# A change to a kernel

A Trainium2 kernel in raw Bass. Each change is traced through the code before it is run; then its result is given, and at the end why.

## The inputs

From the reference program:

~~~python
kernel_name = 'mk_dlrm_tower_d1_rec_r8_5a50c4'
~~~

The reference program's inputs, by name, type and shape:

~~~text
r_dense_features: float32 [2048, 128]
ids: int32 [2048, 26]
tbl_0: float32 [1000, 128]
tbl_1: float32 [12500, 128]
tbl_2: float32 [12500, 128]
tbl_3: float32 [1000, 128]
tbl_4: float32 [1250, 128]
tbl_5: float32 [125000, 128]
tbl_6: float32 [12500, 128]
tbl_7: float32 [1000, 128]
tbl_8: float32 [1250, 128]
tbl_9: float32 [1000, 128]
tbl_10: float32 [12500, 128]
tbl_11: float32 [1000, 128]
tbl_12: float32 [1250, 128]
tbl_13: float32 [1250, 128]
tbl_14: float32 [1250, 128]
tbl_15: float32 [1250, 128]
tbl_16: float32 [12500, 128]
tbl_17: float32 [1000, 128]
tbl_18: float32 [1250, 128]
tbl_19: float32 [12500, 128]
tbl_20: float32 [12500, 128]
tbl_21: float32 [1250, 128]
tbl_22: float32 [1000, 128]
tbl_23: float32 [1250, 128]
tbl_24: float32 [12500, 128]
tbl_25: float32 [1000, 128]
W_top1: float32 [607, 512]
b_top1: float32 [512]
W_top2: float32 [512, 256]
b_top2: float32 [256]
W_top3: float32 [256, 1]
~~~

## The kernel

This version passes the check below.

~~~python
from contextlib import ExitStack
import numpy as np
import concourse.bass as bass
from concourse import mybir
P = 128
TILES = 4
BLK = TILES * P
TABLES = 26
PICKED = [0, 3, 7, 9, 11, 17, 22]
GATHERED = [f for f in range(TABLES) if f not in PICKED]
NPICK = len(PICKED)
NG = len(GATHERED)
NF = TABLES + 1
DENSE = NG
PAIRS = NF * (NF - 1) // 2
PT = 3
PW = PAIRS // PT
ROWS = 1000
RT = 8
RW = ROWS // RT
KEPT = 4
SOON = NPICK - KEPT
RING = 3
WIDE = 2
GROUPS = P // 4
NW = 32
USED = 4 * NW - (NW - NF + 1)
ALU = mybir.AluOpType
ACT = mybir.ActivationFunctionType
F32 = mybir.dt.float32
F32R = mybir.dt.float32r
I32 = mybir.dt.int32
def place_of_feature():
    return [1 + f for f in GATHERED] + [0] + [1 + f for f in PICKED]
def pair_rows():
    feature = place_of_feature()
    rows = []
    for j in range(1, NF):
        for i in range(j):
            a, b = sorted((feature[i], feature[j]))
            rows.append(P + a * NF - a * (a + 1) // 2 + b - a - 1)
    return np.array(rows)
def build(nc, tables, ids_g, ids_p, dense, consts, w_pairs, w_dense, b1, w2, last, y):
    NB = dense.shape[1] // BLK
    H1, H2 = w2.shape
    O1 = H1 // P
    FOURS = [list(range(a, min(a + 4, NG))) for a in range(0, NG, 4)]
    LAST = len(FOURS) - 1
    def tile_fills(t):
        return [("tile", t, n) for n in range(len(FOURS))]
    def picks(*some):
        return [("pick", n) for n in some]
    EARLY = picks(0, 1, 2) + tile_fills(0) + picks(3) + tile_fills(1) + picks(4, 5) + tile_fills(2)
    EARLY += picks(6) + tile_fills(3)
    assert SOON == 3 and KEPT == 4
    FILLS = {what: (n % 4, "dve" if what[0] == "tile" and what[1] > 0 and what[2] % 2 else "act")
             for n, what in enumerate(EARLY)}
    a, b, c, d = [(len(EARLY) + n) % 4 for n in range(4)]
    FILLS |= {("back", 0): (c, "act"), ("back", 1): (d, "dve"), ("back", 2): (c, "act"),
              ("one", 0): (a, "dve"), ("one", 1): (b, "act"), ("one", 2): (d, "dve"),
              ("one", 3): (c, "act"), ("two", 0): (a, "dve"), ("two", 1): (b, "dve"),
              ("two", 2): (d, "dve"), ("two", 3): (c, "dve")}
    ORDER = list(FILLS)
    assert PT == 3 and O1 == 4 and 2 * P == H2
    def left_out(i, what):
        return isinstance(i, int) and i == NB - 1 and what[0] == "pick" and what[1] >= SOON
    def before(i, what, signalled=False):
        return sum(FILLS[x][0] == FILLS[what][0] and not (signalled and x[0] == "pick")
                   and not left_out(i, x) for x in ORDER[:ORDER.index(what)])
    def in_block(bank, signalled=False):
        return sum(FILLS[x][0] == bank and not (signalled and x[0] == "pick") for x in ORDER)
    def ahead(i):
        return isinstance(i, int) and i == -1
    def pick_bank(i, pick):
        return pick - SOON if ahead(i) else FILLS["pick", pick][0]
    def out_count(i, what):
        return i * in_block(FILLS[what][0]) + before(i, what) + 2
    G_TILE = GROUPS // 8
    TURNS = [[list(range(a, a + 4)), list(range(a + 4, min(a + 7, NF)))] for a in range(1, NF, 7)]
    G_TURN = TILES * G_TILE
    G_USES = G_TURN + len(TURNS)
    HOTS = NPICK * RT
    assert G_USES % 2 == 0
    def on(s, n):
        return (n + 1 - s) // 2
    AHEAD = KEPT * RT
    def hot_count(i, n):
        return i * HOTS + n + 1 + AHEAD
    def hot_user(n):
        return max([m for m in range(n) if m % RING == n % RING] or
                   [m - HOTS for m in range(HOTS) if m % RING == n % RING])
    def table_of(pick):
        return (pick + KEPT) % NPICK
    def ids_buffer(i, pick):
        return (pick + ahead(i)) % WIDE
    def ids_count(i, pick):
        w = ids_buffer(i, pick)
        if ahead(i):
            return (pick - SOON) // WIDE + 1
        return KEPT // WIDE + i * len(range(w, NPICK, WIDE)) + pick // WIDE + 1
    with ExitStack() as ctx:
        def sb(name, shape, dt=F32):
            return ctx.enter_context(nc.sbuf_tensor(name, shape, dt))
        def psum(name, shape):
            return ctx.enter_context(nc.psum_tensor(name, shape, F32))
        def sem(name):
            return ctx.enter_context(nc.semaphore(name))
        rows = [sb(f"rows{t}", [P, DENSE + 1, P]) for t in range(TILES)]
        emb = sb("emb", [P, TILES, P * NW])
        emb_f = emb[:, :, :].rearrange("d t (s f) -> d f t s", f=NW)
        emb_q = emb[:, :, :].rearrange("d t (g q f) -> d f q t g", q=4, f=NW)
        hi = [sb(f"hi{f}", [RW, RT, P], F32R) for f in range(NPICK)]
        lo = [sb(f"lo{f}", [RW, RT, P], F32R) for f in range(NPICK)]
        onehot = sb("onehot", [RW, RING, BLK], F32R)
        ids_wide = sb("ids_wide", [P, WIDE, BLK], I32)
        idx = [sb(f"idx{t}", [P, NG], I32) for t in range(TILES)]
        dots = sb("dots", [P, (NF - 1) * P])
        dots_j = dots[:, :].rearrange("p (j g) -> p j g", j=NF - 1)
        raw = [dots[0:RW, s * RT * P:(s + 1) * RT * P].rearrange("p (k d) -> p k d", k=RT)
               for s in range(3)]
        raw += [rows[t][0:RW, a:a + RT, :] for t in (2, 3) for a in (0, RT)]
        h1 = dots[:, 0:O1 * BLK].rearrange("p (o s) -> p o s", o=O1)
        pairs = sb("pairs", [P, 4, PAIRS])
        feats_h2 = sb("feats_h2", [P, PT, BLK])
        feats = feats_h2[0:PW, :, :]
        h2 = feats_h2[:, 0, :].rearrange("p (a n) -> p a n", a=2)
        wd_second = feats_h2[:, 1, 0:H1]
        last_in = feats_h2[:, 2, :]
        zeros = feats_h2[:, 0, :]
        b2_row, w3_row = emb_f[:, NF, 0:2, :], emb_f[:, NF + 1, 0:2, :]
        kept = [emb_f[:, NF + 2 + f, :, :].rearrange("d (a b) s -> d a b s", a=2)
                for f in range(KEPT - 1)] + [emb_f[:, NF:NF + 2, 2:TILES, :]]
        assert KEPT == NW - NF - 1 and TILES == 4
        const = sb("const", [P, P + RT])
        ident = const[:, 0:P]
        row_no = const[0:RW, P:P + RT]
        wp = sb("wp", [PW, PT, H1])
        wd = sb("wd", [P, H1])
        w2_sb = sb("w2_sb", [P, O1, H2])
        b1_sb = sb("b1_sb", [P, O1])
        y_sb = sb("y_sb", [P, 4])
        bank = [psum(f"bank{s}", [P, BLK]) for s in range(4)]
        psG = [psum(f"psG{s}", [P, 8, P]) for s in range(2)]
        const_in = sem("const_in")
        weights_in = sem("weights_in")
        raw_in = [sem(f"raw_in{f}") for f in range(NPICK)]
        hi_done, lo_done = sem("hi_done"), sem("lo_done")
        rows_done = sem("rows_done")
        moved = sem("moved")
        dense_placed = sem("dense_placed")
        zeros_made = sem("zeros_made")
        wd_done = sem("wd_done")
        idx_in = [sem(f"idx_in{t}") for t in range(TILES)]
        wide_in = [sem(f"wide_in{w}") for w in range(WIDE)]
        rows_in = [sem(f"rows_in{t}") for t in range(TILES)]
        dense_in = [sem(f"dense_in{t}") for t in range(TILES)]
        rows_read = [sem(f"rows_read{t}") for t in range(TILES)]
        gather_begun = sem("gather_begun")
        hot_made, hot_free = sem("hot_made"), sem("hot_free")
        bank_full = [sem(f"bank_full{s}") for s in range(4)]
        bank_out = [sem(f"bank_out{s}") for s in range(4)]
        G_full = [sem(f"G_full{s}") for s in range(2)]
        G_out_act = [sem(f"G_out_act{s}") for s in range(2)]
        G_out_dve = [sem(f"G_out_dve{s}") for s in range(2)]
        h2_sum, h2_done = sem("h2_sum"), sem("h2_done")
        y_out = sem("y_out")
        block = ctx.enter_context(nc.Block())
        def drain(eng, name, i, what, copy, *args):
            s, by = FILLS[what]
            if by == name:
                eng.wait_ge(bank_full[s], i * in_block(s, True) + before(i, what, True) + 1)
                copy(*args).then_inc(bank_out[s], 1)
        def drain_tile(eng, name, i, t, copy):
            for n, four in enumerate(FOURS):
                s = FILLS["tile", t, n][0]
                drain(eng, name, i, ("tile", t, n), copy, emb_f[:, four[0]:four[-1] + 1, t, :],
                      bank[s][:, 0:len(four) * P].rearrange("d (f s) -> d f s", s=P))
        def drain_dots(eng, i, t, part, samples, G_out, copy):
            for n in part:
                use = t * G_TILE + n
                s = use % 2
                g = t * GROUPS + 8 * n
                eng.wait_ge(G_full[s], i * on(s, G_USES) + on(s, use + 1))
                for q in samples:
                    end = min(NW * q + NW, USED)
                    last = copy(dots_j[NW * q:end, :, g:g + 8].rearrange("p j g -> p g j"),
                                psG[s][NW * q:end, :, q * (NF - 1):(q + 1) * (NF - 1)])
                last.then_inc(G_out[s], 1)
        def drain_pairs(eng, i, half, G_out, copy):
            for n, banks in enumerate(TURNS):
                use = G_TURN + n
                s = use % 2
                eng.wait_ge(G_full[s], i * on(s, G_USES) + on(s, use + 1))
                for k, j in enumerate(banks[half]):
                    at = j * (j - 1) // 2
                    last = copy(pairs[:, :, at:at + j],
                                psG[s][:, 4 * half + k, :].rearrange("g (q i) -> g q i", q=4)[:, :, 0:j])
                last.then_inc(G_out[s], 1)
        def drain_feats(eng, name, i, copy):
            for k in range(PT):
                s = FILLS["back", k][0]
                drain(eng, name, i, ("back", k), copy, feats[:, k, :], bank[s][0:PW, :])
        def drain_layers(eng, name, i, relu):
            for o in range(O1):
                s = FILLS["one", o][0]
                drain(eng, name, i, ("one", o), relu, h1[:, o, :], bank[s][:, :], b1_sb[:, o:o + 1])
        KEPT_AT = [(3,), (4, 5), (6,)]
        FIRST, SECOND = range(G_TILE - 1), range(G_TILE - 1, G_TILE)
        @block.sync
        def _(sp):
            def load_idx(i, t):
                sp.dma_start(idx[t][:, :], ids_g[bass.ds(i * BLK + t * P, P), :]
                             ).then_inc(idx_in[t], 16)
            def load_dense(i, t):
                sp.dma_start(rows[t][:, DENSE, :], dense[:, bass.ds(i * BLK + t * P, P)]
                             ).then_inc(dense_in[t], 16)
            load_idx(0, 0)
            for f in range(NPICK):
                sp.dma_start(raw[f], tables[PICKED[f]].rearrange("(p k) d -> p k d", k=RT)
                             ).then_inc(raw_in[f], 16)
                if f % 2:
                    load_dense(0, f // 2)
                    load_idx(0, f // 2 + 1)
            load_dense(0, TILES - 1)
            with sp.Fori(0, NB - 1) as i:
                for t in range(TILES):
                    sp.wait_ge(rows_read[t], i + 2)
                    load_idx(i + 1, t)
                    load_dense(i + 1, t)
            sp.wait_ge(y_out, 16 * NB)
        @block.gpsimd
        def _(pool):
            with pool.Fori(0, NB) as i:
                for t in range(TILES):
                    pool.wait_ge(idx_in[t], i * 16 + 16)
                    pool.wait_ge(rows_read[t], i + 1)
                    if t >= 2:
                        pool.wait_ge(lo_done, NPICK)
                    pool.sem_inc(gather_begun, 1)
                    for n in range(NG):
                        pool.indirect_dma_start(
                            rows[t][:, n, :], None, tables[GATHERED[n]],
                            bass.IndirectOffsetOnAxis(idx[t][:, n:n + 1], 0)).then_inc(rows_in[t], 16)
        @block.scalar
        def _(act):
            def copy(out, in_):
                return nc.scalar.copy(out, in_)
            def relu(out, in_, bias):
                return nc.scalar.activation(out, in_, ACT.Relu, bias=bias)
            def load_wide(i, pick):
                f, block = table_of(pick), i + (pick >= SOON)
                act.dma_start(ids_wide[:, ids_buffer(i, pick), :],
                              ids_p[f:f + 1, bass.ds(block * BLK, BLK)].to_broadcast([P, BLK])
                              ).then_inc(wide_in[ids_buffer(i, pick)], 16)
            def next_ids(i, pick, last=False):
                act.wait_ge(hot_made, hot_count(i, (pick + 1) * RT - 1))
                if ahead(i) and pick + WIDE >= NPICK:
                    load_wide(0, pick + WIDE - NPICK)
                elif pick + WIDE < (SOON if last else NPICK):
                    load_wide(i, pick + WIDE)
                elif not last:
                    load_wide(i + 1, pick % WIDE)
            def drain_pick(i, pick):
                act.wait_ge(hot_free, hot_count(i, (pick + 1) * RT - 1) + RING)
                s = pick_bank(i, pick)
                if pick < SOON:
                    copy(emb_f[:, DENSE + 1 + table_of(pick), :, :],
                         bank[s][:, :].rearrange("d (t s) -> d t s", t=TILES)
                         ).then_inc(bank_out[s], 1)
                else:
                    copy(kept[pick - SOON], bank[s][:, :].rearrange("d (a b s) -> d a b s", a=2, b=2)
                         ).then_inc(bank_out[s], 1)
            def place_dense(i, t):
                act.wait_ge(dense_in[t], i * 16 + 16)
                copy(emb_f[:, DENSE, t, :], rows[t][:, DENSE, :]).then_inc(dense_placed, 1)
            def move_kept(i):
                for pick in range(SOON, NPICK):
                    s = pick_bank(i, pick)
                    act.wait_ge(bank_out[s], 1 if ahead(i) else out_count(i, ("pick", pick)))
                    copy(emb_f[:, DENSE + 1 + table_of(pick), :, :
                               ].rearrange("d (a b) s -> d a b s", a=2),
                         kept[pick - SOON]).then_inc(moved, 1)
            load_wide(-1, SOON)
            act.dma_start(const[:, :], consts).then_inc(const_in, 16)
            load_wide(-1, SOON + 1)
            for f in range(NPICK):
                act.wait_ge(raw_in[f], 16)
                copy(hi[f][:, :, :], raw[f]).then_inc(hi_done, 1)
            loads = [[(wd[:, :], w_dense[0]), (wd_second, w_dense[1]),
                      (last_in, last.to_broadcast([P, 2 * H2])), (b1_sb[:, :], b1)],
                     [(wp[:, :, :], w_pairs.rearrange("(k p) n -> p k n", p=PW))],
                     [(w2_sb[:, :, :], w2.rearrange("(k p) n -> p k n", p=P))], []]
            for pick in range(SOON, NPICK):
                next_ids(-1, pick)
                drain_pick(-1, pick)
                for out, in_ in loads[pick - SOON]:
                    act.dma_start(out, in_).then_inc(weights_in, 16)
            move_kept(-1)
            act.wait_ge(weights_in, 6 * 16)
            for n, row in enumerate((b2_row, w3_row)):
                copy(row, last_in[:, n * H2:(n + 1) * H2].rearrange("p (t s) -> p t s", t=2)
                     ).then_inc(rows_done, 1)
            def work(i, last=False):
                for pick in range(SOON):
                    next_ids(i, pick, last)
                    drain_pick(i, pick)
                place_dense(i, 0)
                drain_tile(act, "act", i, 0, copy)
                if not last:
                    next_ids(i, SOON)
                for t in range(TILES):
                    drain_dots(act, i, t, FIRST, (0, 1), G_out_act, copy)
                    if t < TILES - 1:
                        if not last:
                            for pick in KEPT_AT[t]:
                                if t >= 1:
                                    next_ids(i, pick)
                                drain_pick(i, pick)
                        place_dense(i, t + 1)
                        drain_tile(act, "act", i, t + 1, copy)
                    drain_dots(act, i, t, SECOND, (0, 1), G_out_act, copy)
                drain_pairs(act, i, 0, G_out_act, copy)
                drain_feats(act, "act", i, copy)
                act.wait_ge(weights_in, 6 * 16)
                drain_layers(act, "act", i, relu)
                if not last:
                    move_kept(i)
                act.wait_ge(h2_done, i * 4 + 4)
                act.dma_start(y[:, bass.ds(i * BLK, BLK)].rearrange("o (p q) -> (o p) q", q=4),
                              y_sb[:, :]).then_inc(y_out, 16)
                act.wait_ge(y_out, i * 16 + 16)
            with act.Fori(0, NB - 1) as i:
                work(i)
            work(NB - 1, last=True)
        @block.vector
        def _(dve):
            def add_bias(out, in_):
                return nc.vector.tensor_tensor(out.rearrange("p (t s) -> p t s", t=2),
                                               in_.rearrange("p (t s) -> p t s", t=2), b2_row, ALU.add)
            def copy(out, in_):
                return nc.vector.tensor_copy(out, in_)
            def relu(out, in_, bias):
                return nc.vector.tensor_scalar(out, in_, bias, 0.0, ALU.add, ALU.max)
            def make_lo(f):
                dve.wait_ge(hi_done, f + 1)
                nc.vector.tensor_tensor(lo[f][:, :, :], raw[f], hi[f][:, :, :].bitcast(F32),
                                        ALU.subtract).then_inc(lo_done, 1)
            def make_hots(i, part):
                for n in part:
                    pick, k = divmod(n, RT)
                    if k == 0:
                        dve.wait_ge(wide_in[ids_buffer(i, pick)], ids_count(i, pick) * 16)
                    dve.wait_ge(hot_free, hot_count(i, hot_user(n)) + RING)
                    nc.vector.tensor_scalar(onehot[:, n % RING, :], ids_wide[0:RW, ids_buffer(i, pick), :],
                                            row_no[:, k:k + 1], None, ALU.is_equal
                                            ).then_inc(hot_made, 1)
            def hots_of(first, last):
                return range(first * RT + RING, (last + 1) * RT)
            def first_hots(pick):
                return range(pick * RT, pick * RT + RING)
            def start_block(i, last=False):
                make_hots(i, hots_of(0, SOON - 1))
                if not last:
                    make_hots(i, range(SOON * RT, (SOON + 1) * RT))
            def work(i, last=False):
                for t in range(TILES):
                    if t == 3 and not last:
                        make_hots(i + 1, first_hots(0))
                    drain_dots(dve, i, t, FIRST, (2, 3), G_out_dve, copy)
                    if t < TILES - 1:
                        if t >= 1 and not last:
                            make_hots(i, hots_of(KEPT_AT[t][0], KEPT_AT[t][-1]))
                        drain_tile(dve, "dve", i, t + 1, copy)
                        if t <= 1 and not last:
                            make_hots(i, first_hots(KEPT_AT[t + 1][0]))
                    drain_dots(dve, i, t, SECOND, (2, 3), G_out_dve, copy)
                drain_pairs(dve, i, 1, G_out_dve, copy)
                drain_feats(dve, "dve", i, copy)
                drain_layers(dve, "dve", i, relu)
                for q in range(4):
                    s = FILLS["two", q][0]
                    drain(dve, "dve", i, ("two", q), add_bias, h2[:, q % 2, :],
                          bank[s][:, 0:H2])
                    dve.wait_ge(bank_out[s], out_count(i, ("two", q)))
                    nc.vector.scalar_tensor_tensor(
                        h2[:, q % 2, :].rearrange("p (t s) -> p t s", t=2),
                        h2[:, q % 2, :].rearrange("p (t s) -> p t s", t=2), 0.0, w3_row,
                        ALU.max, ALU.mult, accum_out=y_sb[:, q:q + 1]).then_inc(h2_done, 1)
            nc.vector.memset(zeros, 0.0).then_inc(zeros_made, 1)
            dve.wait_ge(const_in, 16)
            make_hots(-1, first_hots(SOON))
            make_lo(0)
            for f in range(NPICK):
                if f + 1 < NPICK:
                    make_lo(f + 1)
                i, pick = (-1, SOON + f) if f < KEPT else (0, f - KEPT)
                make_hots(i, range(pick * RT + (RING if f == 0 else 0), (pick + 1) * RT))
            make_hots(0, range(SOON * RT, (SOON + 1) * RT))
            dve.wait_ge(weights_in, 6 * 16)
            nc.vector.tensor_tensor(wd[:, :], wd[:, :], wd_second, ALU.add).then_inc(wd_done, 1)
            with dve.Fori(0, NB - 2) as i:
                work(i)
                start_block(i + 1)
            work(NB - 2)
            start_block(NB - 1, last=True)
            work(NB - 1, last=True)
        @block.tensor
        def _(pe):
            def free_bank(i, *what):
                s = FILLS[what][0]
                pe.wait_ge(bank_out[s], out_count(i, what) - 1)
                return bank[s]
            def copied(i, *what):
                s = FILLS[what][0]
                pe.wait_ge(bank_out[s], out_count(i, what))
            def all_copied(i, *what):
                upto = [x for x in ORDER[:ORDER.index(what) + 1] if not left_out(i, x)]
                for s in range(4):
                    copied(i, *[x for x in upto if FILLS[x][0] == s][-1])
            def filled(last, *what):
                last.then_inc(bank_full[FILLS[what][0]], 1)
            def G_slot(i, use):
                s = use % 2
                pe.wait_ge(G_out_act[s], i * on(s, G_USES) + on(s, use) + 1)
                pe.wait_ge(G_out_dve[s], i * on(s, G_USES) + on(s, use) + 1)
                return s
            def G_copied(i, n):
                for s in range(2):
                    pe.wait_ge(G_out_act[s], i * on(s, G_USES) + on(s, n) + 1)
                    pe.wait_ge(G_out_dve[s], i * on(s, G_USES) + on(s, n) + 1)
            pe.wait_ge(zeros_made, 1)
            for _ in range(5):
                nc.tensor.matmul(bank[3][:, :], zeros[:, 0:P], zeros, start=True, stop=True)
            pe.sem_inc(hot_free, RING)
            for free in (*rows_read, *G_out_act, *G_out_dve):
                pe.sem_inc(free, 1)
            pe.wait_ge(const_in, 16)
            def pick(i, n):
                f = table_of(n)
                pe.wait_ge(lo_done, f + 1)
                out = bank[pick_bank(i, n)] if ahead(i) else free_bank(i, "pick", n)
                for k in range(RT):
                    hot = n * RT + k
                    pe.wait_ge(hot_made, hot_count(i, hot))
                    nc.tensor.matmul(out[:, :], hi[f][:, k, :], onehot[:, hot % RING, :],
                                     start=(k == 0), stop=False)
                    nc.tensor.matmul(out[:, :], lo[f][:, k, :], onehot[:, hot % RING, :],
                                     start=False, stop=(k == RT - 1)).then_inc(hot_free, 1)
            def turn_tile(i, t):
                pe.wait_ge(rows_in[t], i * (16 * NG) + 16 * NG)
                for n, four in enumerate(FOURS):
                    out = free_bank(i, "tile", t, n)
                    for k, f in enumerate(four):
                        last = nc.tensor.transpose(out[:, k * P:(k + 1) * P], rows[t][:, f, :], ident)
                    filled(last, "tile", t, n)
            def products(i, t, part):
                for n in part:
                    s = G_slot(i, t * G_TILE + n)
                    for k in range(8):
                        at = 4 * (8 * n + k) * NW
                        group = emb[:, t, at:at + 4 * NW]
                        last = nc.tensor.matmul(
                            psG[s][0:USED, k, 0:4 * (NF - 1)], group[:, 0:USED],
                            group.rearrange("d (q f) -> d q f", q=4)[:, :, 1:NF],
                            start=True, stop=True)
                    last.then_inc(G_full[s], 1)
            def one_dense(i, o):
                out = free_bank(i, "one", o)
                nc.tensor.matmul(out[:, :], wd[:, o * P:(o + 1) * P], emb_q[:, DENSE],
                                 start=True, stop=False)
            def work(i, last=False):
                for n in range(SOON):
                    pick(i, n)
                turn_tile(i, 0)
                if not last:
                    pick(i, SOON)
                pe.wait_ge(rows_done, 2)
                pe.wait_ge(moved, i * KEPT + KEPT)
                for t in range(TILES):
                    all_copied(i, "tile", t, LAST)
                    pe.wait_ge(dense_placed, i * TILES + t + 1)
                    pe.sem_inc(rows_read[t], 1)
                    products(i, t, FIRST)
                    if t < TILES - 1:
                        if t >= 1 and not last:
                            for n in KEPT_AT[t]:
                                pick(i, n)
                        turn_tile(i, t + 1)
                        if not last:
                            for n in KEPT_AT[t]:
                                copied(i, "pick", n)
                    products(i, t, SECOND)
                pe.wait_ge(weights_in, 6 * 16)
                pe.wait_ge(wd_done, 1)
                one_dense(i, 0)
                G_copied(i, G_TURN)
                for n, banks in enumerate(TURNS):
                    s = G_slot(i, G_TURN + n)
                    for half in range(2):
                        for k, j in enumerate(banks[half]):
                            done = nc.tensor.transpose(psG[s][:, 4 * half + k, 0:USED],
                                                       dots_j[0:USED, j - 1, :],
                                                       ident[0:USED, 0:USED])
                    done.then_inc(G_full[s], 1)
                one_dense(i, 1)
                G_copied(i, G_USES)
                for k in range(PT):
                    out = free_bank(i, "back", k)
                    for q in range(4):
                        done = nc.tensor.transpose(out[0:PW, q * P:(q + 1) * P],
                                                   pairs[:, q, k * PW:(k + 1) * PW], ident)
                    filled(done, "back", k)
                for o in range(O1):
                    if o >= 2:
                        one_dense(i, o)
                    out = bank[FILLS["one", o][0]]
                    for k in range(PT):
                        copied(i, "back", k)
                        done = nc.tensor.matmul(out[:, :], wp[:, k, o * P:(o + 1) * P],
                                                feats[:, k, :], start=False, stop=(k == PT - 1))
                    filled(done, "one", o)
                for q in range(4):
                    out = free_bank(i, "two", q)
                    for k in range(O1):
                        copied(i, "one", k)
                        done = nc.tensor.matmul(out[:, 0:H2], h1[:, k, q * P:(q + 1) * P],
                                                w2_sb[:, k, :], start=(k == 0), stop=(k == O1 - 1))
                    filled(done, "two", q)
            for n in range(SOON, NPICK):
                pick(-1, n)
            with pe.Fori(0, NB - 1) as i:
                work(i)
            work(NB - 1, last=True)
def kernel(**inputs):
    import concourse.bacc as bacc
    from concourse.bass_utils import run_bass_kernel_spmd
    ids = np.asarray(inputs["ids"])
    w1 = np.asarray(inputs["W_top1"])
    batch = ids.shape[0]
    arrays = {f"tbl_{f}": np.ascontiguousarray(inputs[f"tbl_{f}"]) for f in range(TABLES)}
    arrays["ids_g"] = np.ascontiguousarray(ids[:, GATHERED])
    arrays["ids_p"] = np.ascontiguousarray(ids[:, PICKED].T)
    arrays["dense"] = np.ascontiguousarray(np.asarray(inputs["r_dense_features"]).T)
    consts = np.zeros((P, P + RT), np.float32)
    consts[:, :P] = np.eye(P)
    consts[:, P:] = RT * np.arange(P)[:, None] + np.arange(RT)
    arrays["consts"] = consts
    arrays["w_pairs"] = np.ascontiguousarray(w1[pair_rows()])
    arrays["w_dense"] = np.ascontiguousarray(np.stack([w1[:P], w1[P + PAIRS:]]))
    arrays["b1"] = np.ascontiguousarray(np.asarray(inputs["b_top1"]).reshape(-1, P).T)
    arrays["w2"] = np.ascontiguousarray(inputs["W_top2"])
    arrays["last"] = np.concatenate([np.asarray(inputs["b_top2"]),
                                     np.asarray(inputs["W_top3"])[:, 0]])[None, :]
    nc = bacc.Bacc("TRN2", target_bir_lowering=False, num_devices=1)
    ap = {n: nc.dram_tensor(n, a.shape, mybir.dt.from_np(a.dtype), kind="ExternalInput").ap()
          for n, a in arrays.items()}
    y = nc.dram_tensor("y", (1, batch), F32, kind="ExternalOutput").ap()
    build(nc, [ap[f"tbl_{f}"] for f in range(TABLES)], ap["ids_g"], ap["ids_p"], ap["dense"],
          ap["consts"], ap["w_pairs"], ap["w_dense"], ap["b1"], ap["w2"], ap["last"], y)
    result = run_bass_kernel_spmd(nc, [arrays], core_ids=[0])
    return np.asarray(result.results[0]["y"]).reshape(batch, 1)
~~~

## The check

Each version is built for the chip and then run in the instruction-level simulator with its race detector on. The run must end, and the outputs must be finite and agree with the reference within bounds. A version can fail by a data race, a semaphore race, a deadlock, NaN or inf, wrong values, a read of memory that it has not written, or a refusal by the build. The simulator fills memory that was never written with NaN and refuses most reads of bytes that still belong to an earlier tile. The race detector takes semaphore waits and drains, with what follows from them, as order. Queue order serves between TensorE's matmuls and transposes, except in the row-tile case below; on another engine it does not order a compute instruction's write after an earlier compute instruction's read, whatever the distance. It also counts as data races, when nothing orders them, two engines on one PSUM bank and 32-partition quadrant, reads included; two matmuls from different row tiles of one tiling mode into one bank and quadrant; and two Pool instructions in which different Q7 cores both read or both write the same 16 partitions, the cores being counted from each operand's start partition. A wait on an engine's compute instruction covers its earlier compute instructions. Most reads of SBUF or PSUM bytes last written under another tensor's name are refused, padding included.

## Change 1, to the kernel above

~~~diff
--- before.py
+++ after.py
@@ -53,13 +53,13 @@
     EARLY = picks(0, 1, 2) + tile_fills(0) + picks(3) + tile_fills(1) + picks(4, 5) + tile_fills(2)
     EARLY += picks(6) + tile_fills(3)
     assert SOON == 3 and KEPT == 4
-    FILLS = {what: (n % 4, "dve" if what[0] == "tile" and what[1] > 0 and what[2] % 2 else "act")
+    FILLS = {what: (n % 4, "dve" if what[0] == "tile" and what[2] % 2 else "act")
              for n, what in enumerate(EARLY)}
     a, b, c, d = [(len(EARLY) + n) % 4 for n in range(4)]
-    FILLS |= {("back", 0): (c, "act"), ("back", 1): (d, "dve"), ("back", 2): (c, "act"),
-              ("one", 0): (a, "dve"), ("one", 1): (b, "act"), ("one", 2): (d, "dve"),
-              ("one", 3): (c, "act"), ("two", 0): (a, "dve"), ("two", 1): (b, "dve"),
-              ("two", 2): (d, "dve"), ("two", 3): (c, "dve")}
+    FILLS |= {("back", 0): (c, "act"), ("back", 1): (d, "dve"),
+              ("one", 0): (a, "dve"), ("one", 1): (b, "act"), ("one", 2): (c, "dve"),
+              ("one", 3): (d, "act"), ("two", 0): (a, "dve"), ("two", 1): (b, "dve"),
+              ("two", 2): (c, "dve"), ("two", 3): (d, "dve")}
     ORDER = list(FILLS)
     assert PT == 3 and O1 == 4 and 2 * P == H2
     def left_out(i, what):
@@ -76,11 +76,13 @@
     def out_count(i, what):
         return i * in_block(FILLS[what][0]) + before(i, what) + 2
     G_TILE = GROUPS // 8
-    TURNS = [[list(range(a, a + 4)), list(range(a + 4, min(a + 7, NF)))] for a in range(1, NF, 7)]
+    TURNS = [[list(range(a, a + 4)), list(range(a + 4, a + 7))] for a in range(1, NF - 5, 7)]
+    TURNS += [[[NF - 5, NF - 4, NF - 3], [NF - 2, NF - 1]]]
+    assert sum((a + b for a, b in TURNS), []) == list(range(1, NF))
     G_TURN = TILES * G_TILE
-    G_USES = G_TURN + len(TURNS)
+    G_BACK = G_TURN + len(TURNS)
+    G_USES = G_BACK + 1
     HOTS = NPICK * RT
-    assert G_USES % 2 == 0
     def on(s, n):
         return (n + 1 - s) // 2
     AHEAD = KEPT * RT
@@ -196,10 +198,16 @@
                     last = copy(pairs[:, :, at:at + j],
                                 psG[s][:, 4 * half + k, :].rearrange("g (q i) -> g q i", q=4)[:, :, 0:j])
                 last.then_inc(G_out[s], 1)
-        def drain_feats(eng, name, i, copy):
-            for k in range(PT):
+        def drain_feats(eng, name, i, half, G_out, copy):
+            for k in range(PT - 1):
                 s = FILLS["back", k][0]
                 drain(eng, name, i, ("back", k), copy, feats[:, k, :], bank[s][0:PW, :])
+            s = G_BACK % 2
+            eng.wait_ge(G_full[s], i * on(s, G_USES) + on(s, G_USES))
+            at = half * BLK // 2
+            copy(feats[:, PT - 1, at:at + BLK // 2],
+                 psG[s][0:PW, 4 * half:4 * half + 2, :].rearrange("p q g -> p (q g)")
+                 ).then_inc(G_out[s], 1)
         def drain_layers(eng, name, i, relu):
             for o in range(O1):
                 s = FILLS["one", o][0]
@@ -320,7 +328,7 @@
                         drain_tile(act, "act", i, t + 1, copy)
                     drain_dots(act, i, t, SECOND, (0, 1), G_out_act, copy)
                 drain_pairs(act, i, 0, G_out_act, copy)
-                drain_feats(act, "act", i, copy)
+                drain_feats(act, "act", i, 0, G_out_act, copy)
                 act.wait_ge(weights_in, 6 * 16)
                 drain_layers(act, "act", i, relu)
                 if not last:
@@ -354,14 +362,20 @@
                     nc.vector.tensor_scalar(onehot[:, n % RING, :], ids_wide[0:RW, ids_buffer(i, pick), :],
                                             row_no[:, k:k + 1], None, ALU.is_equal
                                             ).then_inc(hot_made, 1)
+            NEXT = 2
             def hots_of(first, last):
                 return range(first * RT + RING, (last + 1) * RT)
             def first_hots(pick):
                 return range(pick * RT, pick * RT + RING)
             def start_block(i, last=False):
-                make_hots(i, hots_of(0, SOON - 1))
+                make_hots(i, range(RING + NEXT, SOON * RT))
+                turn_first(i, last)
+            def turn_first(i, last=False):
                 if not last:
-                    make_hots(i, range(SOON * RT, (SOON + 1) * RT))
+                    make_hots(i, first_hots(SOON))
+                drain_tile(dve, "dve", i, 0, copy)
+                if not last:
+                    make_hots(i, hots_of(SOON, SOON))
             def work(i, last=False):
                 for t in range(TILES):
                     if t == 3 and not last:
@@ -375,13 +389,15 @@
                             make_hots(i, first_hots(KEPT_AT[t + 1][0]))
                     drain_dots(dve, i, t, SECOND, (2, 3), G_out_dve, copy)
                 drain_pairs(dve, i, 1, G_out_dve, copy)
-                drain_feats(dve, "dve", i, copy)
+                drain_feats(dve, "dve", i, 1, G_out_dve, copy)
                 drain_layers(dve, "dve", i, relu)
                 for q in range(4):
                     s = FILLS["two", q][0]
                     drain(dve, "dve", i, ("two", q), add_bias, h2[:, q % 2, :],
                           bank[s][:, 0:H2])
                     dve.wait_ge(bank_out[s], out_count(i, ("two", q)))
+                    if q == 3 and not last:
+                        make_hots(i + 1, range(RING, RING + NEXT))
                     nc.vector.scalar_tensor_tensor(
                         h2[:, q % 2, :].rearrange("p (t s) -> p t s", t=2),
                         h2[:, q % 2, :].rearrange("p (t s) -> p t s", t=2), 0.0, w3_row,
@@ -395,7 +411,7 @@
                     make_lo(f + 1)
                 i, pick = (-1, SOON + f) if f < KEPT else (0, f - KEPT)
                 make_hots(i, range(pick * RT + (RING if f == 0 else 0), (pick + 1) * RT))
-            make_hots(0, range(SOON * RT, (SOON + 1) * RT))
+            turn_first(0)
             dve.wait_ge(weights_in, 6 * 16)
             nc.vector.tensor_tensor(wd[:, :], wd[:, :], wd_second, ALU.add).then_inc(wd_done, 1)
             with dve.Fori(0, NB - 2) as i:
@@ -503,19 +519,29 @@
                                                        ident[0:USED, 0:USED])
                     done.then_inc(G_full[s], 1)
                 one_dense(i, 1)
-                G_copied(i, G_USES)
+                G_copied(i, G_BACK)
                 for k in range(PT):
-                    out = free_bank(i, "back", k)
+                    if k < PT - 1:
+                        out = free_bank(i, "back", k)[0:PW, :].rearrange("p (q g) -> p q g", q=4)
+                    else:
+                        out = psG[G_BACK % 2][0:PW, :, :]
                     for q in range(4):
-                        done = nc.tensor.transpose(out[0:PW, q * P:(q + 1) * P],
-                                                   pairs[:, q, k * PW:(k + 1) * PW], ident)
-                    filled(done, "back", k)
+                        at = q if k < PT - 1 else 4 * (q // 2) + q % 2
+                        done = nc.tensor.transpose(out[:, at, :], pairs[:, q, k * PW:(k + 1) * PW],
+                                                   ident)
+                    if k < PT - 1:
+                        filled(done, "back", k)
+                    else:
+                        done.then_inc(G_full[G_BACK % 2], 1)
                 for o in range(O1):
                     if o >= 2:
                         one_dense(i, o)
                     out = bank[FILLS["one", o][0]]
                     for k in range(PT):
-                        copied(i, "back", k)
+                        if k < PT - 1:
+                            copied(i, "back", k)
+                        else:
+                            G_copied(i, G_USES)
                         done = nc.tensor.matmul(out[:, :], wp[:, k, o * P:(o + 1) * P],
                                                 feats[:, k, :], start=False, stop=(k == PT - 1))
                     filled(done, "one", o)
~~~

### Trace

1. The hunks, in order.
- FILLS: odd fours of tile 0 go to "dve"; ("back", 2) leaves the `bank` rotation; "one" and "two" banks for o, q = 2, 3 swap between c and d.
- TURNS: last group becomes 22-24 and 25-26; G_BACK is added, G_USES = G_BACK + 1, and the evenness assert goes.
- `drain_feats`: third feature block is read from `psG`, half by ScalarE, half by VectorE, with `G_full`/`G_out`.
- ScalarE call site gets half 0.
- VectorE: NEXT, `start_block`, `turn_first`; hots reordered around a tile 0 drain.
- VectorE tail: half 1; hots 3 and 4 made before the last `scalar_tensor_tensor`.
- VectorE start: `turn_first(0)`.
- TensorE: third block transposed into `psG[G_BACK % 2]`, with `G_copied(i, G_USES)` before its use.

2. Banks. NG = 19, so there are five fours; EARLY has 7 + 20 = 27 entries. So a, b, c, d = 3, 0, 1, 2. Tile 0 is entries 3..7, in banks 3, 0, 1, 2, 3. New order: back 0 in 1, back 1 in 2; one 0..3 in 3, 0, 1, 2; two 0..3 in 3, 0, 1, 2. ORDER must equal TensorE's order within each bank. Bank 1: back 0, one 2, two 2. Bank 2: back 1, one 3, two 3. Bank 3: one 0, two 0. Bank 0: one 1, two 1. All match `work`. `one_dense(i, 2)` runs `free_bank`, which waits for back 0's copy. ("back", 2) has neither `filled` nor a drain through `bank` now, so no count is left over.

3. Do two engines incrementing one `bank_out` make an ambiguous wait? Bank 0 now has pick 0 (ScalarE), tile 0 four 1 (VectorE), pick 3 (ScalarE). TensorE fills each only after `pe.wait_ge(bank_out[s], out_count(i, what) - 1)`, and every copy waits for its own fill through `bank_full` or `hot_free`. The increments are therefore a chain. `all_copied(i, "tile", 0, LAST)` waits for entries 4, 5, 6, 7 in banks 0, 1, 2, 3; the VectorE copies into `emb` are included, so products read finished data.

4. G counts with an odd G_USES. G_TILE = 4, G_TURN = 16, four turns, G_BACK = 20, G_USES = 21. `on(0, 21)` = 11, `on(1, 21)` = 10. Slot 0 takes uses 0, 2, ..., 20, which is 11; slot 1 takes 10. Each block restarts at slot 0, and the formulas use `i * on(s, G_USES)` per slot, so parity is never carried over. Block 1 use 0 waits for `G_out` at 11 + 0 + 1 = 12, that is, initial 1 plus 11 drains of block 0, including the back drain. Evenness was not needed by any printed expression.

5. TURNS. `range(1, 22, 7)` gives 1, 8, 15: pieces 1-7, 8-14, 15-21. The added one holds 22, 23, 24 and 25, 26. The assert holds. The generator's a, b are local. Slots `4 * half + k` agree between `nc.tensor.transpose(psG[s][:, 4 * half + k, 0:USED]` and `drain_pairs`.

6. The new back block in slot 0. TensorE first passes `G_copied(i, G_BACK)`: both slots at 10 + 1 in block 0, so all pair drains are out and `pairs` is complete. It writes at = 0, 1, 4, 5 on 117 partitions. A `psG` tensor is 4 KiB per partition, two banks: 0 and 1 lie in the first, 4 and 5 in the second. ScalarE reads `4 * half:4 * half + 2` = 0:2, VectorE 4:6, so the readers use different banks. Both wait for `G_full[0]` = 11, raised by the last transpose. Shapes are [117, 256] each, going to feats columns 0:256 and 256:512, which match q = 0, 1 and q = 2, 3. Both PSUM reads are legal on those engines.

7. Consumption of feats block 2. For k = 2 TensorE waits `G_copied(i, G_USES)`: slot 0 at 12, slot 1 at 11 in block 0. ScalarE raises `G_out_act[0]` 11 times (8 dots, 2 turns, 1 back), plus the initial 1: 12. VectorE likewise. Neither engine waits for layer 0 before its half: `drain_feats` precedes `drain_layers`. No cycle.

8. Does VectorE's new write to feats block 2 hit live `last_in`? ScalarE reads `last_in[:, 256:512]` for `w3_row` and raises `rows_done`; TensorE waits `rows_done` 2 before products, and VectorE's write waits for a later `G_full`. In later blocks the previous readers are TensorE's layer matmuls, ahead of the transposes whose completion VectorE awaits; a wait on an engine's compute instruction covers its earlier compute instructions. Ordered.

9. Layer drains. one 2 moves to bank 1 on VectorE, one 3 to bank 2 on ScalarE. `h1` overlays `dots`; a drain waits for `bank_full`, which follows TensorE's waits for all G drains. TensorE waits for all four copies before each "two" matmul. VectorE's b1 read follows its own `weights_in` wait.

10. Hots sequence for block i + 1. At t == 3: 0..2. At q == 3: `range(RING, RING + NEXT)` = 3, 4. `start_block`: 5..23, then `first_hots(3)` = 24..26, the drain, then `hots_of(3, 3)` = 27..31. Work goes on at 32. Nothing is skipped or doubled. In the startup loop picks 0..2 (0..23) are made, then `turn_first(0)` gives 24..31. For the last block, 3 and 4 come from `work(NB - 2)`, 5..23 from `start_block`, no pick 3.

11. Can hots 3 and 4 deadlock before the last `scalar_tensor_tensor`? Hot 3 waits for TensorE to consume hot 0 of block i + 1, hot 4 for hot 1. TensorE, after two 3, runs `pick(i + 1, 0)`, which needs bank 0's two 1 drained, already done by VectorE, and hots 0 and 1, made at t == 3. `lo_done` is long met. ScalarE, held at `h2_done`, is not needed: pick 0's ids were loaded after pick 6 by `next_ids`. So VectorE goes on to the final instruction. Its h2 input was already covered by the `bank_out` wait standing before the hots.

12. Can `turn_first` deadlock? VectorE drains fours 1 and 3 (banks 0, 2). TensorE fills them after picks 0..2, whose hots (to 23) are all made. Pick 2's ids come from `next_ids(i, 0)` after hot 7; pick 3's from `next_ids(i, 1)` after hot 15. Four 4 in bank 3 needs four 0 copied, by ScalarE inside `drain_tile`, before its `next_ids(i, SOON)`. Hot 27 then needs hot 24 consumed; TensorE does `pick(i, 3)` straight after `turn_tile(i, 0)`, bank 0 being freed by VectorE's drain of four 1. Hots 24..26 are made before that drain. No cycle. At startup the drain also waits for `rows_in[0]`; that gather waits only for `idx_in[0]` and the initial `rows_read`, not for VectorE's later `wd` work. `wd_done` is needed first at `one_dense`, well after.

13. WAR on `emb`: VectorE writes features 4-7 and 12-15 of tile 0 for block i + 1. It waits for `bank_full` of transposes queued after all products and `one_dense` reads of block i. ScalarE's dense, kept and row columns are other bytes. `left_out` with a symbolic i + 1 is false by `isinstance`, as needed inside the loop.

14. New views: `free_bank(...)[0:PW, :].rearrange(...)` and `psG[...][0:PW, :, :]` give [117, 128] outputs inside one bank. No memory grows.

15. Weighing: no fault found. The riskiest access is the split read of slot 0 at use 20 followed by use 0 of the next block in the same slot; it is closed by `pe.wait_ge(G_out_act[s], i * on(s, G_USES) + on(s, use) + 1)` and its `G_out_dve` twin. The next risk, hots 3 and 4 ahead of the last accumulation, closes through bank 0's earlier drain. The forecast is that the version passes.

Verdict before the run: it passes the check (chance of passing: 90 in 100).

### Result

The version passed the check.

## Why change 1 passed

A near version failed with a data race:

~~~text
PsumBankConflict: PSUM bank conflict (core 0): Activation READ(psG0) and the earlier DVE READ(psG0) both use PSUM bank 4, partitions 0-31, and nothing orders them: the earlier instruction is DVE instruction #153 and engine Activation is only synchronized with DVE instructions through #151.
Prior Instruction I-1306 : DVE TensorCopy wait:S[G_full0]>=R[DVE_tmp_1303] out=[dt.float32@feats_h2_set+1280:[[1536, 117], [1, 256]]] in=[dt.float32@psG0_set+256:[[1024, 117], [1, 256]]]  update:S[G_out_dve0]++1
[cut]
~~~

From that version to this one:

~~~diff
--- before.py
+++ after.py
@@ -207,5 +207,5 @@
             at = half * BLK // 2
             copy(feats[:, PT - 1, at:at + BLK // 2],
-                 psG[s][0:PW, 2 * half:2 * half + 2, :].rearrange("p q g -> p (q g)")
+                 psG[s][0:PW, 4 * half:4 * half + 2, :].rearrange("p q g -> p (q g)")
                  ).then_inc(G_out[s], 1)
         def drain_layers(eng, name, i, relu):
@@ -525,7 +525,8 @@
                         out = free_bank(i, "back", k)[0:PW, :].rearrange("p (q g) -> p q g", q=4)
                     else:
-                        out = psG[G_BACK % 2][0:PW, 0:4, :]
+                        out = psG[G_BACK % 2][0:PW, :, :]
                     for q in range(4):
-                        done = nc.tensor.transpose(out[:, q, :], pairs[:, q, k * PW:(k + 1) * PW],
+                        at = q if k < PT - 1 else 4 * (q // 2) + q % 2
+                        done = nc.tensor.transpose(out[:, at, :], pairs[:, q, k * PW:(k + 1) * PW],
                                                    ident)
                     if k < PT - 1:
~~~

The place that could most easily break is the third feature block, moved into `psG[G_BACK % 2]`, slot 0, and read by two engines at once. ScalarE copies half 0 and VectorE half 1; both wait only on `G_full[0]`, so nothing orders the two reads against each other. The rule, from the PSUM skill page and the check, is that two engines may not use one bank and 32-partition quadrant unordered, reads included.

A `psG` tensor is `[P, 8, P]` in fp32, 4 KiB per partition, hence two 2 KiB banks of four 128-column pieces. `psG[s][0:PW, 4 * half:4 * half + 2, :]` gives ScalarE pieces 0 and 1 and VectorE pieces 4 and 5, which lie in different banks. `at = q if k < PT - 1 else 4 * (q // 2) + q % 2` makes TensorE write 0, 1, 4, 5 to match.

The near version used `2 * half:2 * half + 2` and wrote pieces 0 to 3. Its message shows VectorE reading at `psG0_set+256` with 256 columns, i.e. pieces 2 and 3, in bank 4 along with ScalarE's read, and Activation synchronized with DVE only through #151, not #153.

On a chip. No chip run of this version is shown, and a pass in the simulator leaves that open.

The trace in hindsight. The forecast was right. Step 6 decided it: it placed pieces 0, 1 and 4, 5 in separate banks, which is exactly what the near version lacked. The counts recomputed hold: 27 early entries, G_USES 21, eleven uses of slot 0 and ten of slot 1, `G_out` at 12 and 11 after block 0. One sentence of step 9 is too strong, without effect on the verdict: TensorE does not wait for all four copies before each "two" matmul, since `copied(i, "one", k)` makes it wait for copy k just before the matmul that reads `h1[:, k, ...]`, which is enough. The pass settles the doubts of steps 11 and 12 about hots made ahead of the last accumulation and around the tile 0 drain, for the simulator. Step 15 ranked the reuse of slot 0 across blocks as riskiest, above the bank split.

To carry over. When a PSUM tile's evacuation is divided between ScalarE and VectorE under one shared wait, check that each engine's share lies in its own 2 KiB bank (or its own quadrant), since even two unordered reads conflict.
